# A change to a kernel

A Trainium2 kernel in raw Bass. Each change is traced through the code before it is run; then its result is given, and at the end why.

## The inputs

From the reference program:

~~~python
kernel_name = 'mk_sandwich_d2_jaxref_r8_217b43'
~~~

The reference program's inputs, by name, type and shape:

~~~text
L0_attn_hidden_states: float32 [2, 1024, 256]
L0_attn_Wq: float32 [2048, 256]
L0_attn_bq: float32 [2048]
L0_attn_Wk: float32 [2048, 256]
L0_attn_bk: float32 [2048]
L0_attn_Wv: float32 [2048, 256]
L0_attn_bv: float32 [2048]
L0_attn_Wo: float32 [256, 2048]
L0_attn_bo: float32 [256]
L0_ffn_w1: float32 [704, 256]
L0_ffn_w2: float32 [704, 256]
L0_ffn_w3: float32 [256, 704]
L1_attn_wq: float32 [256, 256]
L1_attn_wk: float32 [256, 64]
L1_attn_wv: float32 [256, 64]
L1_attn_wo: float32 [256, 256]
L1_ffn_w_gate: float32 [1024, 256]
L1_ffn_w_up: float32 [1024, 256]
L1_ffn_w_down: float32 [256, 1024]
~~~

## The kernel

This version passes the check below. Parts that the changes do not touch are left out, as marked.

~~~python
from contextlib import ExitStack
import concourse.bass as bass
from concourse import mybir
F32 = mybir.dt.float32
F16 = mybir.dt.float16
BF16 = mybir.dt.bfloat16
ALU = mybir.AluOpType
ACT = mybir.ActivationFunctionType
AX = mybir.AxisListType
P = 128
B, S, D = 2, 1024, 256
NT = B * S // P
TB = S // P
KT = D // P
BANK = 512
EPS = 1e-5
WSCALE = 64.0
MASKED = -1e30
H0, HD0 = 16, 128
# ... lines 20 to 22 left out
class Core:
# ... lines 24 to 30 left out
        self.ident = self.sb("ident", [P, P], F32)
        self.ident_b = self.sb("ident_b", [P, P], BF16)
        self.ones_b = self.sb("ones_b", [P, P], BF16)
        self.ones = self.sb("ones", [P, P], F32)
        self.mask_kq = self.sb("mask_kq", [P, P], BF16)
        self.mask_qk = self.sb("mask_qk", [P, P], BF16)
# ... lines 37 to 39 left out
    def sb(self, name, shape, dt, ctx=None):
        return (ctx or self.ctx).enter_context(self.nc.sbuf_tensor(name, shape, dt))
    def sem(self, name):
        self.sems.append(self.nc.alloc_semaphore(name=name))
        return self.sems[-1]
    def stand_alone(self, eng):
        eng.sem_inc(self.passed, 1)
# ... lines 47 to 75 left out
def boundary(c, name, add_y, make_xT, out=None):
# ... lines 77 to 79 left out
    with ExitStack() as ctx:
        sb = lambda n, shape, dt=F32: c.sb(f"{name}_{n}", shape, dt, ctx)
        sem = lambda n: c.sem(f"{name}_{n}")
# ... lines 83 to 93 left out
        with nc.Block() as block:
            @block.vector
            def _(dve):
                steps = [0]
# ... lines 98 to 151 left out
            def _(act):
                for n, w in enumerate(which):
# ... lines 154 to 156 left out
                    if w == "y":
                        with act.Fori(0, NT // PER) as i:
                            for j in range(PER):
                                t = i * PER + j
                                act.activation(c.y[:, bass.ds(t, 1), :], c.y[:, bass.ds(t, 1), :], ACT.Identity,
                                               bias=shift[:, bass.ds(t, 1)],
                                               scale=rstd[:, bass.ds(t, 1)]).then_inc(y_normed, 1)
                    else:
                        with act.Fori(0, NT // PER) as i:
                            for g in range(PER // GRP):
                                m = i * (PER // GRP) + g
                                for j in range(g * GRP, g * GRP + GRP):
                                    t = i * PER + j
                                    act.activation(xn[:, j, :], c.x[:, bass.ds(t, 1), :], ACT.Identity,
                                                   bias=shift[:, bass.ds(t, 1)],
                                                   scale=rstd[:, bass.ds(t, 1)]).then_inc(xn_ready, 1)
                                act.wait_ge(turned, m + 1)
                                c.stand_alone(act)
                                act.activation(c.xT_hi[:, :, bass.ds(m * GRP * P, GRP * P)],
                                               c.psum[:, g, :].rearrange("p (k n) -> p k n", k=KT),
                                               ACT.Copy).then_inc(hi_ready, 1)
# ... lines 178 to 190 left out
            if out is not None:
                @block.sync
                def _(sp):
                    ov = out.rearrange("b (t p) d -> p (b t) d", p=P)
                    for q in range(NT // PER):
                        sp.wait_ge(x_added, PER * (q + 1))
                        sp.dma_start(ov[:, PER * q:PER * q + PER, :], c.x[:, PER * q:PER * q + PER, :]).then_inc(stored, 16)
                    sp.wait_ge(stored, 16 * (NT // PER))
def program(nc, stop, ins, out):
    with ExitStack() as ctx:
# ... lines 201 to 212 left out
        ffn_0(c, ins)
# ... lines 214 to 218 left out
        attention_1(c, ins)
# ... lines 220 to 224 left out
        ffn_1(c, ins)
        boundary(c, "end", True, False, out)
def dump(c, out, what):
    nc = c.nc
    s = c.sem("dumped")
    with nc.Block() as block:
        @block.sync
        def _(sp):
            if what == "xT":
                o = out.rearrange("b s d -> (b s d)")
                sp.dma_start(out.rearrange("b (t p) d -> p (b t) d", p=P), c.x[:, :, :]).then_inc(s, 16)
            else:
                sp.dma_start(out.rearrange("b (t p) d -> p (b t) d", p=P), c.y[:, :, :]).then_inc(s, 16)
            sp.wait_ge(s, 16)
def wait(eng, sem, value):
    if not (isinstance(value, int) and value <= 0):
        eng.wait_ge(sem, value)
def spans(lo, hi):
    while lo < hi:
        end = min(hi, (lo // BANK + 1) * BANK)
        yield lo, end
        lo = end
def attention_0(c, ins):
    nc = c.nc
    SCALE = float(HD0) ** -0.5
# ... lines 250 to 297 stand in the diff
        scores_ready, prob_ready, context_done, summed = sem("scores_ready"), sem("prob_ready"), sem("context_done"), sem("summed")
        ctxT_ready, rsum_ready, out_done, y_added = sem("ctxT_ready"), sem("rsum_ready"), sem("out_done"), sem("y_added")
        def work(slot, a, b):
            return c.psum[:, 6 + slot, a:b]
        def scores(kt, a, b):
            bank = 2 * (kt % 2) + a // BANK
            return c.psum[:, bank, a % BANK:a % BANK + b - a]
        def scores_row(kt, a):
            pair = c.psum[:, 2 * (kt % 2):2 * (kt % 2) + 2, :].rearrange("p b n -> p (b n)")
            return pair[:, a:S]
        def context(a, b):
            return c.psum[:, 4 + a // BANK, a % BANK:a % BANK + b - a]
# ... lines 310 to 316 stand in the diff
                        do_item(item, number, h, b, next_unit)
# ... lines 318 to 338 stand in the diff
            return slice(index * n, index * n + n) if isinstance(index, int) else bass.ds(index * n, n)
        def turn(number):
            return number[1] % 2, number[0] + number[1] // 2
        with nc.Block() as block:
            @block.sync
            def _(sp):
                sp.dma_start(cos[:, :], ins["rope0_cos"]).then_inc(tables, 16)
# ... lines 346 to 359 stand in the diff
            @block.tensor
            def _(pe):
                def do_item(item, number, h, b, w):
# ... lines 363 to 378 stand in the diff
                        tok = slice(wb * S + ch * BANK, wb * S + (ch + 1) * BANK)
                        terms = [(w_hi, c.xT_hi), (w_hi, c.xT_lo), (w_lo, c.xT_hi)]
                        for n, (a, m, k) in enumerate([(a, m, k) for k in range(KT) for a, m in terms]):
                            last = pe.matmul(work(slot, 0, BANK), a[:, j, k, :], m[:, k, tok],
                                             start=(n == 0), stop=(n == 3 * KT - 1))
                    elif kind == "vals":
                        wb = 1 - b
                        pe.wait_ge(wlo_ready, (h + 1 if b else h) * 3 + 3)
                        for t in range(4):
                            tok = slice(wb * S + (item[1] * 4 + t) * P, wb * S + (item[1] * 4 + t + 1) * P)
                            n = 0
                            for k in range(KT):
                                for m, a in ((c.xT_hi, w_hi), (c.xT_hi, w_lo), (c.xT_lo, w_hi)):
                                    last = pe.matmul(work(slot, t * P, (t + 1) * P), m[:, k, tok], a[:, 2, k, :],
# ... lines 393 to 418 stand in the diff
                                             start=True, stop=True)
                    last.then_inc(work_ready[slot], 1)
                def make_scores(u, b, kt):
                    if kt == 0:
                        pe.wait_ge(diag_ready, u * TB + TB)
                    wait(pe, prob_ready, u * TB + kt - 1)
                    keys = slice(kt * P, (kt + 1) * P)
                    pieces = list(spans(kt * P, S))
                    for n, (a, e) in enumerate(pieces):
                        terms = [(hi[1][:, b, keys], hi[0]), (hi[1][:, b, keys], lo[0]), (lo[1][:, b, keys], hi[0])]
                        for m, (kk, qq) in enumerate(terms):
                            pe.matmul(scores(kt, a, e), kk, qq[:, b, a:e], start=(m == 0), stop=False)
                        if n == 0:
                            pe.matmul(scores(kt, a, a + P), c.ident_b[:, :], c.mask_kq[:, :], start=False, stop=False)
                        last = pe.matmul(scores(kt, a, e), c.ones_b[:, :], diag[:, b, a:e], start=False, stop=True)
                    last.then_inc(scores_ready, 1)
                def step_begin(u, b, kt):
                    if kt == 0:
                        make_scores(u, b, 0)
                    if kt + 1 < TB:
                        make_scores(u, b, kt + 1)
                def step_end(u, b, kt):
                    pe.wait_ge(prob_ready, u * TB + kt + 1)
                    if kt == 0:
                        wait(pe, ctxT_ready, u)
                    for a, e in spans(kt * P, S):
                        last = pe.matmul(context(a, e), val[:, b, kt, :], prob[:, kt % NP, a:e],
                                         start=(kt == 0), stop=(kt == (min(e, S) - 1) // P))
                    last.then_inc(context_done, 1)
# ... lines 448 to 508 stand in the diff
                        dve.wait_ge(lin_ready, n + 1)
                        dve.sem_inc(work_free[slot], 1)
                        wait(dve, qk_ready, n - 1)
                        dve.tensor_tensor(rot[0:64, ch, :], lin[64:128, ch, :], sin[64:128, tok], ALU.mult).then_inc(rot_ready, 1)
                        dve.tensor_tensor(rot[64:128, ch, :], lin[0:64, ch, :], sin[0:64, tok], ALU.mult).then_inc(rot_ready, 1)
                        dve.wait_ge(rot_ready, n * 2 + 2)
                        dve.wait_ge(cosd_ready, n + 1)
                        dve.tensor_tensor(rope[:, ch, :], rot[:, ch, :], cosd[:, ch, :], ALU.add).then_inc(rope_ready, 1)
                        dve.wait_ge(rope_ready, n + 1)
                        if j == 0 and ch == 0:
                            wait(dve, scores_ready, w * TB - TB)
                        dve.tensor_copy(hi[j][:, wb, tok], rope[:, ch, :]).then_inc(rhi_ready, 1)
                        dve.wait_ge(rhi_ready, n + 1)
                        dve.tensor_tensor(lo[j][:, wb, tok], rope[:, ch, :], hi[j][:, wb, tok], ALU.subtract).then_inc(qk_ready, 1)
                    elif kind == "vals":
                        i = item[1]
                        dve.wait_ge(work_ready[slot], before + 1)
                        if i == 0:
                            wait(dve, context_done, w * TB - TB)
                        dve.scalar_tensor_tensor(out=val[:, wb, 4 * i:4 * i + 4, :],
                                                 in0=work(slot, 0, BANK).rearrange("p (t n) -> p t n", t=4),
                                                 scalar=1.0 / WSCALE,
                                                 in1=bias_v[:, column(h + 1 if b else h, HD0)].unsqueeze(1).broadcast_to([P, 4, HD0]),
                                                 op0=ALU.mult, op1=ALU.add).then_inc(v_ready, 1)
# ... lines 533 to 557 stand in the diff
                        dve.reciprocal(rsum[:, pb, :], work(slot, 0, TB)).then_inc(rsum_ready, 1)
                        dve.wait_ge(rsum_ready, pu + 1)
                        dve.sem_inc(work_free[slot], 1)
                    elif kind == "out":
                        pu, pb = 2 * h + b - 1, 1 - b
                        dve.wait_ge(work_ready[slot], before + 1)
                        if item[1] == 0:
                            wait(dve, y_added, pu * TB - TB)
                        for t in range(2):
                            tt = item[1] * 2 + t
                            yt = c.y[:, pb * TB + tt, :]
                            dve.scalar_tensor_tensor(out=yt, in0=work(slot, t * D, (t + 1) * D), scalar=rsum[:, pb, tt:tt + 1],
                                                     in1=yt, op0=ALU.mult, op1=ALU.add).then_inc(y_added, 1)
                        dve.wait_ge(y_added, pu * TB + item[1] * 2 + 2)
# ... lines 572 to 578 stand in the diff
                def do_item(item, number, h, b, w):
                    if item[0] == "proj":
                        _, j, ch = item
                        n = w * 4 + 2 * j + ch
                        pool.wait_ge(lin_ready, n + 1)
# ... lines 584 to 590 stand in the diff
                        pool.tensor_tensor(psumk[:, b, 0:P], prob[:, 0, 0:P], c.ones[:, :], ALU.mult).then_inc(summed, 1)
                    elif kt == 1:
                        pool.tensor_tensor(psumk[:, b, P:S], prob[:, 0, P:S], prob[:, 1, P:S], ALU.add).then_inc(summed, 1)
                    else:
                        pool.wait_ge(summed, u * TB + kt)
# ... lines 596 to 601 stand in the diff
    FULL, REST = width // P, width % P
    CH = B * S // BANK
    TC = BANK // P
    WP = 1 if quantised else 2
    UNSCALE = 1.0 if quantised else 1.0 / WSCALE
    TERMS = [(wi, xi) for wi in range(WP) for xi in range(2) if wi + xi <= 1]
    W_EPS = 1e-8
    with ExitStack() as ctx:
        sb = lambda n, shape, dt=F32: c.sb(f"{name}_{n}", shape, dt, ctx)
        sem = lambda n: c.sem(f"{name}_{n}")
        wT = [[sb(f"w{j}T{i}", [P, KT, HT * P] if j < 2 else [P, HT, D], F16) for i in range(WP)] for j in range(3)]
        work_ready, work_free, part_ready = [sem(f"work_ready{i}") for i in range(4)], [sem(f"work_free{i}") for i in range(4)], sem("part_ready")
        def weights():
            with ExitStack() as wctx:
                raw = [c.sb(f"{name}_raw{j}", [P, HT, D] if j < 2 else [P, KT, HT * P], F32, wctx) for j in range(3)]
                flat = [r[:, :, :].rearrange("p a b -> p (a b)") for r in raw]
                padded, loaded = sem("padded"), [sem(f"loaded{j}") for j in range(3)]
                mag, total = c.sb(f"{name}_mag", [P, 3], F32, wctx), c.psum[:, 7, 0:3]
                scrap = c.sb(f"{name}_scrap", [P, HT * D], F32, wctx)
                gam, pos, neg = (c.sb(f"{name}_{n}", [P, 3], F32, wctx) for n in ("gam", "pos", "neg"))
                mag_ready, total_ready, thr = sem("mag_ready"), sem("total_ready"), sem("thr")
                neg_ready, q_ready = sem("neg_ready"), sem("q_ready")
                items = [(j, ht) for j in range(3) for ht in range(HT)]
                with nc.Block() as block:
                    @block.sync
                    def _(sp):
                        if REST:
                            sp.wait_ge(padded, 3)
                        for j in range(3):
                            if j < 2:
                                sp.dma_start(raw[j][:, 0:FULL, :], ins_w[j][0:FULL * P, :].rearrange("(a p) d -> p a d", p=P)).then_inc(loaded[j], 16)
                                if REST:
                                    sp.dma_start(raw[j][0:REST, FULL, :], ins_w[j][FULL * P:width, :]).then_inc(loaded[j], 16)
                            else:
                                sp.dma_start(raw[j][:, :, 0:width], ins_w[j].rearrange("(a p) h -> p a h", p=P)).then_inc(loaded[j], 16)
# ... lines 637 to 645 left out
                    def _(pe):
                        if quantised:
                            pe.wait_ge(mag_ready, 3)
                            pe.matmul(total, c.ones[:, :], mag[:, :], start=True, stop=True).then_inc(total_ready, 1)
                        for n, (j, ht) in enumerate(items):
                            if ht == 0:
                                pe.wait_ge(q_ready, j + 1) if quantised else arrived(pe, j)
                            wait(pe, work_free[n % 4], n // 4)
# ... lines 654 to 656 left out
                            last.then_inc(work_ready[n % 4], 1)
# ... lines 658 to 664 left out
                    def _(act):
                        if quantised:
                            for j in range(3):
                                arrived(act, j)
                                wait(act, mag_ready, j)
                                act.activation(scrap[:, :], flat[j], ACT.Abs, accum_out=mag[:, j:j + 1]).then_inc(mag_ready, 1)
                        for n in range(len(items)):
                            src, dst = parts(n)
                            act.wait_ge(work_ready[n % 4], n // 4 + 1)
                            ins = act.activation(dst[0], src, ACT.Copy, scale=1.0 if quantised else WSCALE)
                            ins.then_inc(work_free[n % 4] if quantised else part_ready, 1)
                    @block.vector
                    def _(dve):
                        if quantised:
                            dve.wait_ge(total_ready, 1)
                            dve.tensor_scalar(gam[:, :], total, 1.0 / (width * D), W_EPS, ALU.mult, ALU.add).then_inc(thr, 1)
# ... lines 681 to 705 left out
        with nc.Block() as block:
# ... lines 707 to 727 left out
            def _(act):
                with act.Fori(0, CH) as ch:
# ... lines 730 to 740 left out
                    for t in range(TC):
                        act.wait_ge(down_made, ch * TC + t + 1)
                        c.stand_alone(act)
                        act.activation(c.y[:, bass.ds(ch * TC + t, 1), :], c.psum[:, 4 + t:5 + t, 0:D], ACT.Copy,
                                       scale=UNSCALE).then_inc(y_ready, 1)
# ... lines 746 to 771 left out
def attention_1(c, ins):
    nc = c.nc
    SCALE = float(HD1) ** -0.5
    J = H1 // G1
# ... lines 776 to 779 left out
    with ExitStack() as ctx:
        sb = lambda n, shape, dt=F32: c.sb(f"a1_{n}", shape, dt, ctx)
        sem = lambda n: c.sem(f"a1_{n}")
# ... lines 783 to 795 left out
        mx = sb("mx", [P, TB, J, 2])
        att = c.y
        with ExitStack() as pctx:
            psb = lambda n, shape, dt=F32: c.sb(f"a1_{n}", shape, dt, pctx)
            cos, sin = psb("cos", [P, S]), psb("sin", [P, S])
            NW = {"q": D, "k": G1 * HD1, "v": G1 * HD1, "o": D}
            raw = {n: psb(f"raw_{n}", [P, KT, w]) for n, w in NW.items()}
            part = {n: [psb(f"w{n}{i}", [P, KT, NW[n]], F16) for i in range(2)] for n in "qkv"}
# ... lines 804 to 812 left out
            with nc.Block() as block:
# ... lines 814 to 838 left out
                def _(act):
# ... lines 840 to 850 left out
                    for half in range(2):
                        act.wait_ge(v_made, half + 1)
                        act.activation(v_all[:, half * 8:half * 8 + 8, :],
                                       c.psum[:, 6 + half, :].rearrange("p (t o) -> p t o", t=8), ACT.Copy,
                                       scale=1.0 / WSCALE).then_inc(v_done, 1)
# ... lines 856 to 918 left out
        KEYS = [("kx", 0), ("kx", 1)]
        QS = [("qx", 0), ("qx", 1)]
        SCAN = []
# ... lines 922 to 927 left out
        MTS = [("mt", 0), ("mt", 1)]
        TURNS = [("ot", 0), ("ot", 1)]
        PREP = KEYS + QS + SCAN + MTS
        ALL = KEYS + QS + TURNS + SCAN + MTS
        def spread(items):
            total = sum(TB - kt for kt in range(TB))
            out, at, cols = [], 0, 0
            for s in range(SUB):
# ... lines 936 to 939 left out
                at = upto
            return out
        FIRST_UNIT, ANY_UNIT, LAST_UNIT = spread(PREP), spread(ALL), spread(TURNS)
        N_FIRST, N_HEAD = 2 * len(PREP) + len(ALL), 2 * len(ALL)
        assert N_FIRST % 2 == 0 and len(ALL) % 2 == 0
        with ExitStack() as actx:
# ... lines 946 to 949 left out
            work_ready, work_free = [sem(f"work_ready{i}") for i in range(2)], [sem(f"work_free{i}") for i in range(2)]
            kp_ready, kd_ready, qp_ready, vg_ready, mx_ready, mcol_ready, qf_ready = (
                sem(n) for n in ("kp_ready", "kd_ready", "qp_ready", "vg_ready", "mx_ready", "mcol_ready", "qf_ready"))
            scores_ready, prob_ready, context_done, o_ready = (
                sem(n) for n in ("scores_ready", "prob_ready", "context_done", "o_ready"))
            rsum_ready, att_ready, turned = sem("rsum_ready"), sem("att_ready"), sem("turned")
            def work(slot, a, b_):
                return c.psum[:, 6 + slot, a:b_]
            def turn(number):
                return number[1] % 2, number[0] + number[1] // 2
            def run(eng, do_item, step_begin, step_end, unit_end=None):
                def unit(g, b, number, steps):
                    for s in range(SUB):
                        step_begin(2 * g + b, b, s // J, s % J)
                        for item in steps[s]:
                            do_item(item, number, g, b)
                            number = (number[0], number[1] + 1)
                        step_end(2 * g + b, b, s // J, s % J)
                    if unit_end:
                        unit_end(2 * g + b, b)
                    return number
                number = (0, 0)
                for item in PREP:
                    do_item(item, number, -1, 1)
                    number = (0, number[1] + 1)
                number = unit(0, 0, number, FIRST_UNIT)
                number = unit(0, 1, number, ANY_UNIT)
                assert number[1] == N_FIRST
                with eng.Fori(1, G1 - 1) as g:
                    base = ((g - 1) * (N_HEAD // 2) + N_FIRST // 2, 0)
                    unit(g, 1, unit(g, 0, base, ANY_UNIT), ANY_UNIT)
                number = ((G1 - 2) * (N_HEAD // 2) + N_FIRST // 2, 0)
                number = unit(G1 - 1, 1, unit(G1 - 1, 0, number, ANY_UNIT), LAST_UNIT)
                for item in TURNS:
                    do_item(item, number, G1, 0)
                    number = (number[0], number[1] + 1)
            def at(index, n=1):
# ... lines 987 to 989 left out
            with nc.Block() as block:
                @block.tensor
                def _(pe):
                    def do_item(item, number, g, b):
                        slot, before = turn(number)
                        wait(pe, work_free[slot], before)
                        wb, kind = 1 - b, item[0]
# ... lines 997 to 1008 left out
                        elif kind == "scan":
# ... lines 1010 to 1013 left out
                            edge, n = e == (t + 1) * P, e - a
# ... lines 1015 to 1044 left out
                    def step_begin(u, b, kt, j):
# ... lines 1046 to 1050 left out
                    def step_end(u, b, kt, j):
                        if j < J - 1:
                            return
                        pe.wait_ge(prob_ready, u * SUB + kt * J + J)
                        pe.wait_ge(vg_ready, u + 1)
                        if kt == 0:
                            wait(pe, o_ready, u)
                        for a, e in spans(kt * P, S):
                            for i in range(J):
                                out = c.psum[i * R:(i + 1) * R, 4 + a // BANK, a % BANK:a % BANK + e - a]
                                last = pe.matmul(out, vg[:, b, kt, :], prob[:, J * (kt % 2) + i, a:e],
                                                 start=(kt == 0), stop=(kt == (e - 1) // P))
                        last.then_inc(context_done, 1)
                    run(pe, do_item, step_begin, step_end)
                @block.scalar
                def _(act):
                    def do_item(item, number, g, b):
                        slot, before = turn(number)
                        wb, w = 1 - b, 2 * g + b + 1
# ... lines 1070 to 1081 left out
                    def step_begin(u, b, kt, j):
# ... lines 1083 to 1087 left out
                    def unit_end(u, b):
                        act.wait_ge(context_done, u * TB + TB)
                        wait(act, turned, (u - 1) * 2)
                        act.activation(o_sb[:, b, :], c.psum[:, 4:6, :].rearrange("p b n -> p (b n)"),
                                       ACT.Copy).then_inc(o_ready, 1)
                    run(act, do_item, step_begin, lambda *a: None, unit_end)
                @block.vector
                def _(dve):
                    def do_item(item, number, g, b):
                        slot, before = turn(number)
                        wb, w, kind = 1 - b, 2 * g + b + 1, item[0]
# ... lines 1099 to 1138 left out
                        elif kind == "ot":
                            i = item[1]
                            pu, pb = 2 * g + b - 1, 1 - b
# ... lines 1142 to 1155 left out
        with nc.Block() as block:
# ... lines 1157 to 1174 left out
            def _(act):
                with act.Fori(0, NT // PER) as i:
                    for g in range(PER // GRP):
# ... lines 1178 to 1180 left out
                        act.activation(c.xT_hi[:, :, bass.ds(m * GRP * P, GRP * P)],
                                       c.psum[:, g, :].rearrange("p (k n) -> p k n", k=KT), ACT.Copy).then_inc(at_hi, 1)
                with act.Fori(0, NT // PER) as i:
                    for j in range(PER):
# ... lines 1185 to 1187 left out
                        act.activation(c.y[:, bass.ds(t, 1), :], c.psum[:, 4 + j:5 + j, 0:D], ACT.Copy, scale=1.0 / WSCALE).then_inc(y_out, 1)
            @block.vector
            def _(dve):
                with dve.Fori(0, NT // PER) as i:
                    for g in range(PER // GRP):
# ... lines 1193 to 1195 left out
                        dve.tensor_tensor(c.xT_lo[:, :, span], c.psum[:, g, :].rearrange("p (k n) -> p k n", k=KT),
                                          c.xT_hi[:, :, span], ALU.subtract).then_inc(at_lo, 1)
_INS = ["L0_attn_hidden_states", "L0_attn_Wq", "L0_attn_bq", "L0_attn_Wk", "L0_attn_bk", "L0_attn_Wv", "L0_attn_bv",
        "L0_attn_Wo", "L0_attn_bo", "L0_ffn_w1", "L0_ffn_w2", "L0_ffn_w3", "L1_attn_wq", "L1_attn_wk", "L1_attn_wv",
        "L1_attn_wo", "L1_ffn_w_gate", "L1_ffn_w_up", "L1_ffn_w_down"]
def shape_constants():
    import numpy as np
    def angles(width):
        exponent = np.arange(0, width, 2, dtype=np.float32) / np.float32(width)
        inv_freq = (np.float32(1.0) / np.power(np.float32(10000.0), exponent)).astype(np.float32)
        return np.arange(S, dtype=np.float32)[:, None] * inv_freq[None, :]
    a0 = angles(HD0).T
    tables = {
# ... lines 1209 to 1211 left out
    a1 = np.repeat(angles(HD1).T, 2, 0)
    sign = np.where(np.arange(HD1) % 2 == 0, -1.0, 1.0).astype(np.float32)[:, None]
    tables["rope1_cos"] = np.tile(np.cos(a1), (P // HD1, 1)) / np.float32(WSCALE)
    tables["rope1_sin"] = np.tile(np.sin(a1) * sign, (P // HD1, 1)) / np.float32(WSCALE)
    tables = {k: np.ascontiguousarray(v, dtype=np.float32) for k, v in tables.items()}
    rep, rows = H1 // G1, P // (H1 // G1)
    sel_q = np.zeros((2, P, KT, G1, P), np.float16)
    sel_k = np.zeros((2, P, G1, P), np.float16)
    for g in range(G1):
        for j in range(rep):
            for d in range(HD1):
                q_row = (g * rep + j) * HD1 + d
                for copy, (q_part, k_part) in enumerate(((0, 0), (0, 1), (1, 0))):
                    sel_q[q_part, q_row % P, q_row // P, g, j * rows + copy * HD1 + d] = 1.0
                    sel_k[k_part, g * HD1 + d, g, j * rows + copy * HD1 + d] = 1.0
    tables["sel_q"], tables["sel_k"] = sel_q, sel_k
    minus = np.zeros((P, 1), np.float32)
    minus[3 * HD1::rows] = -1.0
    tables["minus_row"] = minus
    return tables
def kernel(_stop=None, **inputs):
    import numpy as _np
    import concourse.bacc as _bacc
    from concourse import mybir as _mybir
    from concourse.bass_utils import run_bass_kernel_spmd as _run
    nc = _bacc.Bacc("TRN2", target_bir_lowering=False, num_devices=1)
    arrays, args = {}, {}
# ... lines 1239 to 1244 stand in the diff
        args[name] = nc.dram_tensor(f"in_{name}_dram", a.shape, _mybir.dt.from_np(a.dtype), kind="ExternalInput").ap()
    out = nc.dram_tensor("out_0_dram", (B, S, D), F32, kind="ExternalOutput").ap()
    program(nc, _stop, args, out)
    if _stop is not None:
        return nc, arrays
    r = _run(nc, [arrays], core_ids=[0])
    return r.results[0]["out_0_dram"]
~~~

## The check

Each version is built for the chip and then run in the instruction-level simulator with its race detector on. The run must end, and the outputs must be finite and agree with the reference within bounds. A version can fail by a data race, a semaphore race, a deadlock, NaN or inf, wrong values, a read of memory that it has not written, or a refusal by the build. The simulator fills memory that was never written with NaN and refuses most reads of bytes that still belong to an earlier tile.

## Change 1, to the kernel above

~~~diff
--- before.py
+++ after.py
@@ -250,48 +250,48 @@
     CH = S // BANK
     NP = 4
     inner = H0 * HD0
-    w_in = {j: ins[f"L0_attn_W{n}"] for j, n in enumerate("qkv")}
-    wo_in = ins["L0_attn_Wo"].rearrange("(o p) i -> p o i", p=P)
+    w_in = [ins[f"L0_attn_W{n}"].rearrange("(k p) o -> p k o", p=P) for n in "qkv"]
+    wo_in = ins["L0_attn_Wo"]
     PREP = [("proj", 0, 0), ("proj", 0, 1), ("proj", 1, 0), ("proj", 1, 1)]
     VALS = [("vals", 0), ("vals", 1)]
-    OUTS = [("sums",)] + [("out", i) for i in range(TB // 2)]
-    SCAN = [("scan", t, n) for t in range(TB) for n in range((t * P) // BANK + 1)]
-    WQKV = [("w", j) for j in range(3)]
-    ITEMS = {
-        0: [PREP, VALS + OUTS[0:2], OUTS[2:5] + [("wo",)], SCAN[0:3], SCAN[3:6], SCAN[6:9], SCAN[9:11], SCAN[11:12]],
-        1: [WQKV + PREP, VALS + OUTS[0:2], OUTS[2:5], SCAN[0:3], SCAN[3:6], SCAN[6:9], SCAN[9:11], SCAN[11:12]],
-    }
-    FIRST = WQKV + PREP + VALS + SCAN
-    no_out = lambda steps: [[i for i in s if i[0] not in ("sums", "out")] for s in steps]
-    only_out = lambda steps: [[i for i in s if i[0] in ("sums", "out")] for s in steps]
+    SUMS = [("sums",)]
+    OUTS = [("out", i) for i in range(TB // 2)]
+    SCAN = [("scan", (0, 0), (1, 0))] + [("scan", (t, n)) for t in range(2, TB) for n in range((t * P) // BANK + 1)]
+    ITEMS = [PREP, VALS, SUMS + SCAN[0:2], OUTS[0:1] + SCAN[2:4], OUTS[1:2] + SCAN[4:6], OUTS[2:3] + SCAN[6:8],
+             OUTS[3:4] + SCAN[8:10], SCAN[10:11]]
+    FIRST = PREP + VALS + SCAN
+    no_out = [[i for i in s if i[0] not in ("sums", "out")] for s in ITEMS]
+    only_out = [[i for i in s if i[0] in ("sums", "out")] for s in ITEMS]
     count = lambda steps: sum(map(len, steps))
-    N_FIRST = len(FIRST) + count(no_out(ITEMS[0])) + count(ITEMS[1])
-    N_HEAD = count(ITEMS[0]) + count(ITEMS[1])
-    assert N_FIRST % 2 == 0 and N_HEAD % 2 == 0
+    N_FIRST = len(FIRST) + count(no_out) + count(ITEMS)
+    N_HEAD = 2 * count(ITEMS)
+    assert N_FIRST % 2 == 0 and count(ITEMS) % 2 == 0
     with ExitStack() as ctx:
         sb = lambda n, shape, dt=F32: c.sb(f"a0_{n}", shape, dt, ctx)
         sem = lambda n: c.sem(f"a0_{n}")
         cos, sin = sb("cos", [P, S]), sb("sin", [P, S])
-        w_raw, wo_raw = sb("w_raw", [P, 3, D]), sb("wo_raw", [P, KT, HD0])
+        w_raw = sb("w_raw", [P, 3, KT, P])
         w_hi, w_lo = sb("w_hi", [P, 3, KT, P], F16), sb("w_lo", [P, 3, KT, P], F16)
         woT = sb("woT", [P, D])
-        bias = sb("bias", [P, 2, H0])
+        bias, head_bias = sb("bias", [P, 2, H0]), sb("head_bias", [P, 2])
         bias_v = sb("bias_v", [P, inner])
         lin, rot, cosd, rope = (sb(n, [P, 2, BANK]) for n in ("lin", "rot", "cosd", "rope"))
         hi = {0: sb("q_hi", [P, 2, S], F16), 1: sb("k_hi", [P, 2, S], F16)}
         lo = {0: sb("q_lo", [P, 2, S], F16), 1: sb("k_lo", [P, 2, S], F16)}
         val = sb("val", [P, 2, TB, HD0])
-        mx, nmx = sb("mx", [P, 2, TB, 2]), sb("mxc", [P, 2, TB])
+        mx, mx_all = sb("mx", [P, 2, TB, 2]), sb("mx_all", [P, 2, TB])
         diag = sb("diag", [P, 2, S], BF16)
         prob = sb("prob", [P, NP, S])
         psumk = sb("psumk", [P, 2, S])
+        psumk_hi, psumk_lo = sb("psumk_hi", [P, S], F16), sb("psumk_lo", [P, S], F16)
         ctxT = sb("ctxT", [P, 2, S])
         rsum = sb("rsum", [P, 2, TB])
-        tables, w_loaded, wo_loaded, bias_loaded = sem("tables"), [sem(f"w_loaded{j}") for j in range(3)], sem("wo_loaded"), sem("bias_loaded")
-        w_used = sem("w_used")
+        tables, w_loaded, wo_loaded, bias_loaded = sem("tables"), sem("w_loaded"), sem("wo_loaded"), sem("bias_loaded")
+        w_used, bias_ready = sem("w_used"), sem("bias_ready")
         biasv_loaded, y_started = sem("biasv_loaded"), sem("y_started")
         work_ready, work_free = [sem(f"work_ready{i}") for i in range(2)], [sem(f"work_free{i}") for i in range(2)]
-        whi_ready, wlo_ready, woT_ready = sem("whi_ready"), sem("wlo_ready"), sem("woT_ready")
+        whi_ready, wlo_ready = sem("whi_ready"), sem("wlo_ready")
+        sums_hi, sums_lo = sem("sums_hi"), sem("sums_lo")
         lin_ready, cosd_ready, rot_ready, rope_ready = sem("lin_ready"), sem("cosd_ready"), sem("rot_ready"), sem("rope_ready")
         rhi_ready, qk_ready, v_ready = sem("rhi_ready"), sem("qk_ready"), sem("v_ready")
         mx_ready, diag_ready = sem("mx_ready"), sem("diag_ready")
@@ -310,7 +310,7 @@
         def run(eng, do_item, step_begin, step_end, unit_begin=None, unit_end=None):
             def unit(h, b, number, steps, next_unit):
                 if unit_begin:
-                    unit_begin(2 * h + b, b)
+                    unit_begin(h, b)
                 for kt in range(TB):
                     step_begin(2 * h + b, b, kt)
                     for item in steps[kt]:
@@ -318,21 +318,25 @@
                         number = (number[0], number[1] + 1)
                     step_end(2 * h + b, b, kt)
                 if unit_end:
-                    unit_end(2 * h + b, b)
+                    unit_end(h, b)
                 return number
-            def head(h, number, steps0, steps1):
-                number = unit(h, 0, number, steps0, 2 * h + 1)
-                return unit(h, 1, number, steps1, 2 * h + 2)
             number = (0, 0)
+            if unit_begin:
+                unit_begin(-1, 1)
             for item in FIRST:
                 do_item(item, number, -1, 1, 0)
                 number = (0, number[1] + 1)
-            number = head(0, number, no_out(ITEMS[0]), ITEMS[1])
+            number = unit(0, 0, number, no_out, 1)
+            number = unit(0, 1, number, ITEMS, 2)
             assert number[1] == N_FIRST
             with eng.Fori(1, H0 - 1) as h:
-                head(h, ((h - 1) * (N_HEAD // 2) + N_FIRST // 2, 0), ITEMS[0], ITEMS[1])
-            number = head(H0 - 1, ((H0 - 2) * (N_HEAD // 2) + N_FIRST // 2, 0), ITEMS[0], only_out(ITEMS[1]))
-            for item in OUTS:
+                number = ((h - 1) * (N_HEAD // 2) + N_FIRST // 2, 0)
+                number = unit(h, 0, number, ITEMS, 2 * h + 1)
+                unit(h, 1, number, ITEMS, 2 * h + 2)
+            number = ((H0 - 2) * (N_HEAD // 2) + N_FIRST // 2, 0)
+            number = unit(H0 - 1, 0, number, ITEMS, 2 * H0 - 1)
+            number = unit(H0 - 1, 1, number, only_out, None)
+            for item in SUMS + OUTS:
                 do_item(item, number, H0, 0, None)
                 number = (number[0], number[1] + 1)
         def column(index, n=1):
@@ -346,14 +350,13 @@
                 sp.dma_start(sin[:, :], ins["rope0_sin"]).then_inc(tables, 16)
                 def load_head(h, at):
                     wait(sp, w_used, h)
-                    wait(sp, woT_ready, h)
                     for j in range(3):
-                        sp.dma_start(w_raw[:, j, :], w_in[j][at, :]).then_inc(w_loaded[j], 16)
-                    sp.dma_start(wo_raw[:, :, :], wo_in[:, :, at]).then_inc(wo_loaded, 16)
+                        sp.dma_start(w_raw[:, j, :, :], w_in[j][:, :, at]).then_inc(w_loaded, 16)
                 load_head(0, slice(0, P))
                 for j, n in enumerate("qk"):
                     sp.dma_start(bias[:, j, :], ins[f"L0_attn_b{n}"]).then_inc(bias_loaded, 16)
                 sp.dma_start(bias_v[:, :], ins["L0_attn_bv"].rearrange("(a i) -> a i", a=1).broadcast_to([P, inner])).then_inc(biasv_loaded, 16)
+                sp.dma_start(woT[:, :], wo_in[0:P, :]).then_inc(wo_loaded, 16)
                 sp.dma_start(c.y[:, :, :], ins["L0_attn_bo"].rearrange("(a t i) -> a t i", a=1, t=1).broadcast_to([P, NT, D])).then_inc(y_started, 16)
                 with sp.Fori(1, H0) as h:
                     load_head(h, bass.ds(sp.snap(h * P), P))
@@ -363,16 +366,7 @@
                     slot, before = turn(number)
                     wait(pe, work_free[slot], before)
                     kind = item[0]
-                    if kind == "w":
-                        j = item[1]
-                        pe.wait_ge(w_loaded[j], (h + 1) * 16 + 16)
-                        for k in range(KT):
-                            last = pe.transpose(work(slot, k * P, (k + 1) * P), w_raw[:, j, k * P:(k + 1) * P], c.ident[:, :])
-                    elif kind == "wo":
-                        pe.wait_ge(wo_loaded, h * 16 + 16)
-                        for k in range(KT):
-                            last = pe.transpose(work(slot, k * P, (k + 1) * P), wo_raw[:, k, :], c.ident[:, :])
-                    elif kind == "proj":
+                    if kind == "proj":
                         _, j, ch = item
                         wb = 1 - b
                         pe.wait_ge(wlo_ready, (h + 1 if b else h) * 3 + 1 + j)
@@ -393,26 +387,29 @@
                                                      start=(n == 0), stop=(n == 3 * KT - 1))
                                     n += 1
                     elif kind == "scan":
-                        _, t, part = item
                         wb = 1 - b
                         pe.wait_ge(qk_ready, w * 4 + 4)
-                        a, e = part * BANK, min((part + 1) * BANK, (t + 1) * P)
-                        edge = e == (t + 1) * P
-                        last = pe.matmul(work(slot, 0, e - a), hi[0][:, wb, t * P:(t + 1) * P], hi[1][:, wb, a:e],
-                                         start=True, stop=not edge)
-                        if edge:
-                            last = pe.matmul(work(slot, e - P - a, e - a), c.ident_b[:, :], c.mask_qk[:, :],
-                                             start=False, stop=True)
+                        col = 0
+                        for t, part in item[1:]:
+                            a, e = part * BANK, min((part + 1) * BANK, (t + 1) * P)
+                            edge = e == (t + 1) * P
+                            last = pe.matmul(work(slot, col, col + e - a), hi[0][:, wb, t * P:(t + 1) * P],
+                                             hi[1][:, wb, a:e], start=True, stop=not edge)
+                            col += e - a
+                            if edge:
+                                last = pe.matmul(work(slot, col - P, col), c.ident_b[:, :], c.mask_qk[:, :],
+                                                 start=False, stop=True)
                     elif kind == "sums":
                         pu, pb = 2 * h + b - 1, 1 - b
-                        pe.wait_ge(summed, pu * TB + TB)
+                        pe.wait_ge(sums_lo, pu + 1)
                         for t in range(TB):
-                            last = pe.matmul(work(slot, t, t + 1), psumk[:, pb, t * P:(t + 1) * P], c.ones[:, 0:1],
-                                             start=True, stop=True)
+                            for n, part in enumerate((psumk_hi, psumk_lo)):
+                                last = pe.matmul(work(slot, t, t + 1), part[:, t * P:(t + 1) * P], c.ones_b[:, 0:1],
+                                                 start=(n == 0), stop=(n == 1))
                     elif kind == "out":
                         pu, pb = 2 * h + b - 1, 1 - b
                         pe.wait_ge(ctxT_ready, pu + 1)
-                        pe.wait_ge(woT_ready, (h if b == 0 else h + 1))
+                        pe.wait_ge(wo_loaded, 16 * (h if b == 0 else h + 1))
                         for t in range(2):
                             tt = item[1] * 2 + t
                             last = pe.matmul(work(slot, t * D, (t + 1) * D), ctxT[:, pb, tt * P:(tt + 1) * P], woT[:, :],
@@ -448,61 +445,60 @@
                 run(pe, do_item, step_begin, step_end)
             @block.scalar
             def _(act):
-                act.wait_ge(bias_loaded, 32)
                 def do_item(item, number, h, b, w):
                     slot, before = turn(number)
                     kind = item[0]
-                    if kind == "w":
-                        act.wait_ge(work_ready[slot], before + 1)
-                        wait(act, v_ready, (h + 1) * 4)
-                        act.activation(w_hi[:, item[1], :, :], work(slot, 0, D).rearrange("p (k n) -> p k n", k=KT),
-                                       ACT.Copy, scale=WSCALE).then_inc(whi_ready, 1)
-                    elif kind == "wo":
-                        act.wait_ge(work_ready[slot], before + 1)
-                        act.activation(woT[:, :], work(slot, 0, D), ACT.Copy).then_inc(woT_ready, 1)
-                        act.wait_ge(woT_ready, h + 1)
-                        act.sem_inc(work_free[slot], 1)
-                    elif kind == "proj":
+                    if kind == "proj":
                         _, j, ch = item
                         n = w * 4 + 2 * j + ch
                         act.wait_ge(work_ready[slot], before + 1)
                         wait(act, qk_ready, n - 1)
-                        c.stand_alone(act)
-                        act.activation(lin[:, ch, :], work(slot, 0, BANK), ACT.Identity, bias=bias[:, j, column(h + 1 if b else h)],
+                        if j == 0 and ch == 0:
+                            act.wait_ge(bias_ready, (h + 1 if b else h) + 1)
+                        act.activation(lin[:, ch, :], work(slot, 0, BANK), ACT.Identity, bias=head_bias[:, j:j + 1],
                                        scale=1.0 / WSCALE).then_inc(lin_ready, 1)
+                def unit_begin(h, b):
+                    if b == 0 or (isinstance(h, int) and h == H0 - 1):
+                        return
+                    act.wait_ge(w_loaded, (h + 1) * 48 + 48)
+                    wait(act, v_ready, (h + 1) * 4)
+                    for j in range(3):
+                        act.activation(w_hi[:, j, :, :], w_raw[:, j, :, :], ACT.Copy, scale=WSCALE).then_inc(whi_ready, 1)
                 def step_begin(u, b, kt):
                     act.wait_ge(scores_ready, u * TB + kt + 1)
                     wait(act, context_done, u * TB + kt - NP + 1)
                     wait(act, summed, u * TB + kt - NP + (2 if kt == NP else 1))
                     act.activation(prob[:, kt % NP, kt * P:S], scores_row(kt, kt * P), ACT.Exp,
                                    scale=SCALE).then_inc(prob_ready, 1)
-                def unit_end(u, b):
+                def split_sums(pu, pb):
+                    act.wait_ge(summed, pu * TB + TB)
+                    wait(act, rsum_ready, pu)
+                    act.activation(psumk_hi[:, :], psumk[:, pb, :], ACT.Copy).then_inc(sums_hi, 1)
+                def step_end(u, b, kt):
+                    if kt == 0 and not (isinstance(u, int) and u == 0):
+                        split_sums(u - 1, 1 - b)
+                def unit_end(h, b):
+                    u = 2 * h + b
                     act.wait_ge(context_done, u * TB + TB)
                     wait(act, out_done, u - 1)
                     act.activation(ctxT[:, b, :], c.psum[:, 4:6, :].rearrange("p b n -> p (b n)"),
                                    ACT.Copy).then_inc(ctxT_ready, 1)
-                run(act, do_item, step_begin, lambda *a: None, unit_end=unit_end)
+                    if b == 0 and not (isinstance(h, int) and h == 0):
+                        act.wait_ge(out_done, u)
+                        act.dma_start(woT[:, :], wo_in[column(h, P), :]).then_inc(wo_loaded, 16)
+                run(act, do_item, step_begin, step_end, unit_begin, unit_end)
+                split_sums(2 * H0 - 1, 1)
             @block.vector
             def _(dve):
                 dve.wait_ge(tables, 32)
                 dve.wait_ge(y_started, 16)
                 dve.wait_ge(biasv_loaded, 16)
+                dve.wait_ge(bias_loaded, 32)
                 def do_item(item, number, h, b, w):
                     slot, before = turn(number)
                     kind = item[0]
                     wb = 1 - b
-                    if kind == "w":
-                        j = item[1]
-                        dve.wait_ge(work_ready[slot], before + 1)
-                        dve.wait_ge(whi_ready, (h + 1) * 3 + j + 1)
-                        dve.scalar_tensor_tensor(out=w_lo[:, j, :, :], in0=work(slot, 0, D).rearrange("p (k n) -> p k n", k=KT),
-                                                 scalar=WSCALE, in1=w_hi[:, j, :, :], op0=ALU.mult,
-                                                 op1=ALU.subtract).then_inc(wlo_ready, 1)
-                        dve.wait_ge(wlo_ready, (h + 1) * 3 + j + 1)
-                        dve.sem_inc(work_free[slot], 1)
-                        if j == 2:
-                            dve.sem_inc(w_used, 1)
-                    elif kind == "proj":
+                    if kind == "proj":
                         _, j, ch = item
                         n = w * 4 + 2 * j + ch
                         tok = slice(ch * BANK, (ch + 1) * BANK)
@@ -533,25 +529,30 @@
                         dve.wait_ge(v_ready, w * 2 + i + 1)
                         dve.sem_inc(work_free[slot], 1)
                     elif kind == "scan":
-                        _, t, part = item
-                        two = t * P >= BANK
-                        a, e = part * BANK, min((part + 1) * BANK, (t + 1) * P)
-                        n = w * 16 + (t if t < 4 else 4 + 3 * (t - 4))
                         dve.wait_ge(work_ready[slot], before + 1)
-                        dve.tensor_reduce(mx[:, wb, t, part:part + 1], work(slot, 0, e - a), AX.X, ALU.max).then_inc(mx_ready, 1)
-                        dve.wait_ge(mx_ready, n + 1 + part)
+                        col = 0
+                        for t, part in item[1:]:
+                            n = min(BANK, (t + 1) * P - part * BANK)
+                            ins = dve.tensor_reduce(mx[:, wb, t, part:part + 1], work(slot, col, col + n), AX.X, ALU.max)
+                            col += n
+                            ins.then_inc(mx_ready, 1)
+                        t, part = item[-1]
+                        n = w * 16 + (t if t < 4 else 4 + 3 * (t - 4)) + part + 1
+                        dve.wait_ge(mx_ready, n)
                         dve.sem_inc(work_free[slot], 1)
-                        if two and part == 0:
-                            return
-                        top = mx[:, wb, t, 0:1]
-                        if two:
-                            top = nmx[:, wb, t:t + 1]
-                            dve.tensor_tensor(top, mx[:, wb, t, 0:1], mx[:, wb, t, 1:2], ALU.max).then_inc(mx_ready, 1)
-                            dve.wait_ge(mx_ready, n + 3)
-                        if t == 0:
-                            wait(dve, scores_ready, w * TB - TB)
-                        dve.tensor_scalar(diag[:, wb, t * P:(t + 1) * P], c.ident_b[:, :], top, -1.0,
-                                          ALU.mult, ALU.mult).then_inc(diag_ready, 1)
+                        for t, part in item[1:]:
+                            two = t * P >= BANK
+                            if two and part == 0:
+                                continue
+                            top = mx[:, wb, t, 0:1]
+                            if two:
+                                top = mx_all[:, wb, t:t + 1]
+                                dve.tensor_tensor(top, mx[:, wb, t, 0:1], mx[:, wb, t, 1:2], ALU.max).then_inc(mx_ready, 1)
+                                dve.wait_ge(mx_ready, n + 1)
+                            if t == 0:
+                                wait(dve, scores_ready, w * TB - TB)
+                            dve.tensor_scalar(diag[:, wb, t * P:(t + 1) * P], c.ident_b[:, :], top, -1.0,
+                                              ALU.mult, ALU.mult).then_inc(diag_ready, 1)
                     elif kind == "sums":
                         pu, pb = 2 * h + b - 1, 1 - b
                         dve.wait_ge(work_ready[slot], before + 1)
@@ -572,7 +573,18 @@
                         dve.sem_inc(work_free[slot], 1)
                         if item[1] == TB // 2 - 1:
                             dve.sem_inc(out_done, 1)
-                run(dve, do_item, lambda *a: None, lambda *a: None)
+                def unit_begin(h, b):
+                    if b == 0 or (isinstance(h, int) and h == H0 - 1):
+                        return
+                    for j in range(3):
+                        dve.wait_ge(whi_ready, (h + 1) * 3 + j + 1)
+                        dve.scalar_tensor_tensor(out=w_lo[:, j, :, :], in0=w_raw[:, j, :, :], scalar=WSCALE, in1=w_hi[:, j, :, :],
+                                                 op0=ALU.mult, op1=ALU.subtract).then_inc(wlo_ready, 1)
+                    wait(dve, lin_ready, (h + 1) * 8)
+                    dve.tensor_scalar(head_bias[:, :], bias[:, :, column(h + 1)], 1.0, None, ALU.mult).then_inc(bias_ready, 1)
+                    dve.wait_ge(wlo_ready, (h + 1) * 3 + 3)
+                    dve.sem_inc(w_used, 1)
+                run(dve, do_item, lambda *a: None, lambda *a: None, unit_begin)
             @block.gpsimd
             def _(pool):
                 pool.wait_ge(tables, 32)
@@ -584,7 +596,12 @@
                         wait(pool, rope_ready, n - 1)
                         pool.tensor_tensor(cosd[:, ch, :], lin[:, ch, :], cos[:, ch * BANK:(ch + 1) * BANK],
                                            ALU.mult).then_inc(cosd_ready, 1)
+                def split_sums(pu, pb):
+                    pool.wait_ge(sums_hi, pu + 1)
+                    pool.tensor_tensor(psumk_lo[:, :], psumk[:, pb, :], psumk_hi[:, :], ALU.subtract).then_inc(sums_lo, 1)
                 def step_end(u, b, kt):
+                    if kt == 0 and not (isinstance(u, int) and u == 0):
+                        split_sums(u - 1, 1 - b)
                     pool.wait_ge(prob_ready, u * TB + kt + 1)
                     if kt == 0:
                         wait(pool, out_done, u - 1)
@@ -596,6 +613,7 @@
                         pool.tensor_tensor(psumk[:, b, kt * P:S], psumk[:, b, kt * P:S], prob[:, kt % NP, kt * P:S],
                                            ALU.add).then_inc(summed, 1)
                 run(pool, do_item, lambda *a: None, step_end)
+                split_sums(2 * H0 - 1, 1)
 def ffn(c, name, width, ins_w, quantised):
     nc = c.nc
     HT = -(-width // P)
@@ -1239,6 +1257,8 @@
     inputs = dict(inputs)
     for n in ("L0_attn_bq", "L0_attn_bk"):
         inputs[n] = _np.asarray(inputs[n]).reshape(H0, HD0).T
+    for n in ("L0_attn_Wq", "L0_attn_Wk", "L0_attn_Wv", "L0_attn_Wo"):
+        inputs[n] = _np.asarray(inputs[n]).T
     for name, a in list(inputs.items()) + list(shape_constants().items()):
         a = _np.ascontiguousarray(a)
         arrays[f"in_{name}_dram"] = a
~~~

### Trace

1. The diff, in order.
- Setup: `w_in` becomes host-transposed views, `wo_in` is plain, the items `w` and `wo` vanish, `SCAN` pairs t=0 with t=1, and `ITEMS` is one list.
- Buffers: `w_raw` becomes [P,3,KT,P] and `wo_raw` goes. `head_bias`, `psumk_hi` and `psumk_lo` are new, and `nmx` becomes `mx_all`.
- Semaphores: one `w_loaded`; new `bias_ready`, `sums_hi`, `sums_lo`; `woT_ready` removed.
- `run`: new order of unit calls and a prologue `unit_begin(-1, 1)`.
- sync: loads `w_raw`, and the first `woT` directly.
- tensor: paired scan, sums over two fp16 parts, out waits on `wo_loaded`.
- scalar: weight split in `unit_begin`, `split_sums`, `woT` DMA in `unit_end`.
- vector: `w_lo`, `head_bias`, paired reduce. gpsimd: `psumk_lo`. Host: four transposes.

2. Counts. `SCAN` has 1 pair, 2 items for t=2,3 and 8 for t=4..7, so 11. The slices 0:2, 2:4, 4:6, 6:8, 8:10 and 10:11 cover 11. `ITEMS` holds 4+2+1+4+11 = 22, `FIRST` 17, `no_out` 17. N_FIRST = 56 and N_HEAD = 44. Both asserts hold, and every base is even, so slots alternate correctly between units.

3. Layout. The old code read `w_in[j][at, :]`, so W is (inner, D). Its transpose is (D, inner), and "(k p) o -> p k o" puts the input channel on partitions, which is what the PE transposes gave. `Wo.T` is (inner, D), so `wo_in[0:P, :]` is head 0's [i, o] block, the old `woT`.

4. Can `w_loaded` pass early? `load_head(h)` waits `w_used` h. Head 0 brings 48 and ACT waits (−1+1)*48+48 = 48. Head 1 is issued only after `w_used` is 1, which DVE raises after `wlo_ready` 3; that follows all three `whi_ready` increments and both readers. Each ACT wait equals the total issued, so the shared semaphore gives no partial answer. Last: `unit_begin(14, 1)` waits 768 = 16*48, while h=15 returns.

5. Are `w_hi` and `w_lo` overwritten while PE reads? `wait(act, v_ready, (h + 1) * 4)`: at (0,1) it needs 4, both batches' vals. The vals matmuls follow the projections on PE, whose matmuls complete in program order. DVE writes `w_lo` behind `whi_ready`, which inherits this. PE's `wlo_ready` thresholds 1+j and 3 match one increment per j.

6. `head_bias`. DVE writes head 0 after waiting `bias_loaded` 32; ACT waits `bias_ready` 1. At (0,1) DVE waits `lin_ready` 8, the total of head 0's eight projections, before rewriting, and ACT's next read waits 2. For h in the loop the pair is 8(h+1) and h+2. The source view is [P,2,1] against [P,2]; each has two elements per partition, and the printed `xn[:, j, :]` activation already mixes such ranks. Dropping `stand_alone` accompanies a bias that no longer has a register offset.

7. Paired scan. t=0 uses columns 0:128 with the mask at 0:128; t=1 uses 128:384 with the mask at 256:384. The second `start=True` clears bits over the bank, but the first group has finished and the data stay. DVE reduces 0:128 and 128:384, then waits n = w*16+1+0+1 = w*16+2, two increments. t=4 part 0 waits 5, part 1 waits 6, and the combined maximum waits 7. t=7 ends at 16, so the base for w+1 agrees. Eight diag increments remain per unit, and the t=0 `scores_ready` wait precedes the first diag write.

8. Sums. `split_sums(u - 1, 1 - b)` runs at kt=0 for u=1..31, with unit 31 after `run`: 32 calls on both ACT and Pool. For u=1 ACT waits `summed` 8 and writes hi; Pool waits `sums_hi` 1 and writes lo; PE waits `sums_lo` 1. For u=2 ACT waits `rsum_ready` 1, which follows PE's reads of unit 0's parts, so hi is free; Pool's lo write inherits that through `sums_hi`. Each column's hi/lo pair finishes before the next `start=True`, so no partial sum is lost to cleared bits.

9. Could `psumk[:, b]` be rewritten under a reader? Pool at u=2, kt=0 waits `out_done` 1. PE issued unit 0's sums before its outs, behind both splits. ACT's read ended at `sums_hi` 1.

10. `woT`. `unit_end(h, 0)` waits `out_done` 2h, so units through 2h−1 have been evacuated by DVE and PE is done with head h−1. Its DMA raises `wo_loaded` to 16(h+1). PE needs 16h at b=0 for head h−1 and 16(h+1) at b=1. For h=1 these are 16 and 32; for h=15, 240 and 256; the tail h=16, b=0 asks 256. The SP DMA was complete before ACT's first one could be issued, so increments from two queues do not mix.

11. Is there a cycle in those waits? ACT in `unit_end(h, 0)` waits on outs that sit in steps 3 to 6 of that unit. They need `ctxT_ready` 2h, already given, and `rsum`, which needs ACT's kt=0 split, already issued. DVE in `unit_begin(h, 1)` waits on ACT's split after its own unit (h,0) items are over. Pool at kt=0 has served its projection items before waiting `sums_hi`. ACT's projections need only PE, Pool and DVE work of step 0 or earlier. In the tail ACT's split needs `rsum_ready` 31, made in unit 31. No cycle closes.

12. Operands and space. PE takes fp16 parts with bf16 ones; the Trainium skill does not say whether the two 16-bit types may mix, and fp32 is not among them. Pool touches only SBUF. Per-unit sums of eight near-unit exponentials fit fp16, and lo restores the rounding. The a0 buffers total about 104 KiB and `wo_raw` is gone; growth is near 3 KiB. The ACT DMA uses an unsnapped expression offset, as `bias_v` does on DVE.

13. Weighing. No failure followed. The riskiest new access is the reload of single-buffered `woT`, closed by `act.wait_ge(out_done, u)` and PE's `wo_loaded` wait. What remains is builder acceptance of the mixed 16-bit matmul and the dynamic DMA offset. The forecast is a pass.

Verdict before the run: it passes the check (chance of passing: 84 in 100).

### Result

The version passed the check.

## Why change 1 passed

A near version deadlocked:

~~~text
DeadlockException: Deadlock detected!
simulate(): machine quiescent with 39 timeline(s) still parked — deadlock:
  core 0 I-1988: parked on SemWait { wait: SyncWait { sync_type: semaphore, id: 132, ant_name: Some("a0_sums_lo"), wait_mode: sem_ge_imm, wait_value: Some(32), wait_reg: None }, receive_overhead_ns: 29 }
  core 0 I-3565: parked on SemW
~~~

From that version to this one:

~~~diff
--- before.py
+++ after.py
@@ -471,9 +471,11 @@
                     act.activation(prob[:, kt % NP, kt * P:S], scores_row(kt, kt * P), ACT.Exp,
                                    scale=SCALE).then_inc(prob_ready, 1)
+                def split_sums(pu, pb):
+                    act.wait_ge(summed, pu * TB + TB)
+                    wait(act, rsum_ready, pu)
+                    act.activation(psumk_hi[:, :], psumk[:, pb, :], ACT.Copy).then_inc(sums_hi, 1)
                 def step_end(u, b, kt):
                     if kt == 0 and not (isinstance(u, int) and u == 0):
-                        act.wait_ge(summed, u * TB)
-                        wait(act, rsum_ready, u - 1)
-                        act.activation(psumk_hi[:, :], psumk[:, 1 - b, :], ACT.Copy).then_inc(sums_hi, 1)
+                        split_sums(u - 1, 1 - b)
                 def unit_end(h, b):
                     u = 2 * h + b
@@ -486,4 +488,5 @@
                         act.dma_start(woT[:, :], wo_in[column(h, P), :]).then_inc(wo_loaded, 16)
                 run(act, do_item, step_begin, step_end, unit_begin, unit_end)
+                split_sums(2 * H0 - 1, 1)
             @block.vector
             def _(dve):
~~~

The easiest place to break is the last unit's row sums. `step_end` on ACT splits unit u−1 at kt=0 of unit u, skipping u=0. Units 1 to 31 therefore give 31 splits, covering units 0 to 30. Unit 31 has no following unit, yet the trailing `for item in SUMS + OUTS` makes PE wait `pe.wait_ge(sums_lo, pu + 1)` with pu = 2*16+0−1 = 31, so 32. ACT's `split_sums(2 * H0 - 1, 1)` after `run` supplies the 32nd `sums_hi`, and Pool's matching call supplies the 32nd `sums_lo`.

The near version lacked ACT's final call. `sums_hi` stopped at 31, Pool's last `pool.wait_ge(sums_hi, pu + 1)` needed 32, and `sums_lo` stayed at 31. The message prints the end of that chain, though not the counts reached: I-1988 parked on `a0_sums_lo` with `wait_value: Some(32)`. That I-1988 is PE's tail sums wait is likely, since the message names no engine. The remaining parked timelines are likely consequences.

The final split can itself proceed. `summed` reaches 256 when Pool finishes unit 31, and `rsum_ready` reaches 31 from the sums item inside unit 31. The rule, that the increments must add up to at least the wait value, comes from the code.

The trace in hindsight. The forecast was right. Step 8 decided it: "32 calls on both ACT and Pool" is 31 in-loop splits plus one after `run`, exactly the count the near version missed. Step 11 then checked that the tail split's `rsum_ready` 31 is reachable. One phrase of step 1 is false: `run` has no new order of unit calls, since `head` called `unit(h, 0, ...)` and then `unit(h, 1, ...)` as the inlined calls do; only the item lists, the arguments of `unit_begin` and `unit_end`, the last unit's `next_unit` argument and the prologue call differ. Nothing later rests on it. Recounts agree: 22 items, 56 and 44, 768 for the last weight wait, 16 `mx_ready` per unit, 256 for `wo_loaded`, 3080 bytes of growth. The closing step ranked `woT` as the riskiest access; its waits do close, but the near version's fault lay in the split count. The pass settles step 12's doubts for this checker: the fp16 operand with `c.ones_b`, and the ACT DMA at `column(h, P)`. The chip is not run.

To carry over. When work for unit u−1 is moved into unit u's step, count its calls on every engine of the chain and check that the last unit, which has no successor, gets its call after the loop on each of them.
